# A change to a kernel

A Trainium2 kernel in raw Bass. Each change is traced through the code before it is run; then its result is given, and at the end why.

## The inputs

From the reference program:

~~~python
kernel_name = 'mk_audio_tower_d2_tok_audfeat768_r4_f1310f'
~~~

The reference program's inputs, by name, type and shape:

~~~text
x: float32 [16, 512, 192]
L0_tok_w_qkv: float32 [576, 192]
L0_tok_b_qkv: float32 [576]
L0_tok_w_proj: float32 [192, 192]
L0_tok_b_proj: float32 [192]
L0_attn_qkv_w: float32 [576, 192]
L0_attn_qkv_b: float32 [576]
L0_attn_qkv_B: float32 [576, 192]
L0_attn_proj_w: float32 [192, 192]
L0_attn_proj_b: float32 [192]
L0_attn_proj_B: float32 [192, 192]
L0_ffn_ln1_g: float32 [192]
L0_ffn_ln1_b: float32 [192]
L0_ffn_qkv_w: float32 [192, 576]
L0_ffn_proj_w: float32 [192, 192]
L0_ffn_proj_b: float32 [192]
L0_ffn_ln2_g: float32 [192]
L0_ffn_ln2_b: float32 [192]
L0_ffn_gate_w: float32 [192, 8]
L0_ffn_gate_b: float32 [8]
L0_ffn_w1: float32 [8, 192, 768]
L0_ffn_b1: float32 [8, 768]
L0_ffn_w2: float32 [8, 768, 192]
L0_ffn_b2: float32 [8, 192]
L1_attn_w_qkv: float32 [576, 192]
L1_attn_w_proj: float32 [192, 192]
L1_attn_b_proj: float32 [192]
L1_ffn_w1: float32 [768, 192]
L1_ffn_b1: float32 [768]
L1_ffn_w2: float32 [192, 768]
L1_ffn_b2: float32 [192]
~~~

## The kernel

This version passes the check below. Parts that the changes do not touch are left out, as marked.

~~~python
from contextlib import ExitStack
import numpy as np
import concourse.bass as bass
from concourse import mybir
from concourse.alu_op_type import AluOpType as ALU
ACT = mybir.ActivationFunctionType
F32 = mybir.dt.float32
BF16 = mybir.dt.bfloat16
I32 = mybir.dt.int32
U8 = mybir.dt.uint8
U32 = mybir.dt.uint32
X = mybir.AxisListType.X
P = 128
B = 16
N_IN = 512
C = 192
HEADS = 12
# ... lines 18 to 23 left out
EXPERTS = 8
HIDDEN = 768
HT = HIDDEN // P
T = B * P
TG = 512
NG = T // TG
LN_EPS = 1e-5
SCALE = float(HD) ** -0.5
# ... lines 32 to 34 left out
ROUND = 12582912.0
STREAMS = 2
SHARED = {
# ... lines 38 to 97 left out
def build(nc, x, packed, w1, w2, out):
    with ExitStack() as ctx:
        def sb(name, shape, dt=F32):
            return ctx.enter_context(nc.sbuf_tensor(name, shape, dt))
        sems = {}
        def shared(name):
# ... lines 104 to 106 left out
            part, _, stage = name.partition("_")
            parts = SHARED.get(stage, ())
# ... lines 109 to 114 left out
        def sem(name):
            name = shared(name)[0]
            if name not in sems:
                sems[name] = ctx.enter_context(nc.semaphore(name))
            return sems[name]
        ps = [ctx.enter_context(nc.psum_tensor(f"ps{s}", [P, 4, 512], F32)) for s in range(STREAMS)]
        consts = sb("consts", [P, PACKED])
        def const(name):
            at, rows, cols = OFFSET[name]
            return consts[0:rows, at:at + cols]
        def chunks(name):
            return const(name).rearrange("p (c n) -> p c n", c=2)
        ident = sb("ident", [P, P])
        identb = sb("identb", [P, P], BF16)
# ... lines 129 to 134 stand in the diff
        ARENA = 9984
        FFW_AT = STREAMS * ARENA
        FEAT_AT = FFW_AT + HT * T // 2
        X3_AT = FEAT_AT + 2 * T
        XQ_AT = X3_AT + B * C
        big = sb("big", [P, XQ_AT + T])
        arena = big[:, 0:FFW_AT].rearrange("p (s n) -> p s n", s=STREAMS)
# ... lines 142 to 167 left out
        def f_take(n, rows=P):
# ... lines 169 to 187 left out
        def tk_take(n, rows=P):
# ... lines 189 to 237 left out
        TILES = 2 * T // P + EXPERTS - 1
        ROW = 2 * C
# ... lines 240 to 242 left out
        EARLY = tuple(range(EXPERTS - 1, 2, -1))
        LATE = (2, 1, 0)
# ... lines 245 to 248 left out
        def e_up(e, k):
            return e_all[:, e, k * HIDDEN:(k + 1) * HIDDEN]
        def e_down(e):
            return e_all[:, e, CHUNKS * HIDDEN:W_ROW].rearrange("p (m z) -> p m z", m=HT)
        def stage_set(at, down_at, up_from):
            parts = [big[:, at + k * HIDDEN:at + (k + 1) * HIDDEN] for k in range(2)] + [up_from]
            return parts, down_at.rearrange("p (m n) -> p m n", m=HT)
        w_stage = [stage_set(XQ_AT, consts[:, HIDDEN:HIDDEN + HT * C], consts[:, 0:HIDDEN]),
                   stage_set(X3_AT, big[:, 4352:4352 + HT * C], big[:, X3_AT + 2 * HIDDEN:X3_AT + 3 * HIDDEN]),
                   stage_set(X3_AT, big[:, X3_AT + 3 * HIDDEN:X3_AT + 3 * HIDDEN + HT * C],
                             big[:, X3_AT + 2 * HIDDEN:X3_AT + 3 * HIDDEN])]
        IN_TOK = 3
        lists_at = XQ_AT + 2 * HIDDEN
        def lists(at, words):
            return big[:, lists_at + at:lists_at + at + words]
# ... lines 264 to 270 stand in the diff
        placed = temp(256, 256).rearrange("p (k b e) -> p k b e", k=2, b=B)
        places = temp(512, 128).rearrange("p (b e) -> p b e", b=B)
        place_f = temp(640, 32).rearrange("p (k b) -> p k b", k=2)
        place_i = temp(672, 32).bitcast(I32).rearrange("p (k b) -> p k b", k=2)
        tile_sums = [temp(704 + 12 * k, 12) for k in range(4)]
        upto = temp(256, TILES * EXPERTS).rearrange("p (i e) -> p i e", i=TILES)
        tile_f = temp(752, TILES)
        tile_e = temp(792, TILES).bitcast(I32)
        b1_parts = temp(832, P)[0:EXPERTS * HT, :].bitcast(BF16).rearrange("p (k n) -> p k n", k=2)
        row_parts = consts[:, 3072:3072 + B * ROW // 2].bitcast(BF16).rearrange("p (b n) -> p b n", b=B)
        e_he = [big[:, k * HIDDEN:(k + 1) * HIDDEN] for k in range(2)]
        e_hi, e_lo = ([big[:, 1536 + part * HIDDEN + k * HIDDEN // 2:1536 + part * HIDDEN + (k + 1) * HIDDEN // 2].bitcast(
            BF16) for k in range(2)] for part in range(2))
        e_x = [big[:, 3072 + 256 * k:3072 + 256 * k + 192].bitcast(BF16) for k in range(2)]
        e_xe = [big[:, 3264 + 256 * k:3264 + 256 * k + 64].bitcast(BF16) for k in range(2)]
# ... lines 286 to 302 stand in the diff
        def stores(k):
            return (TILES - k + 3) // 4
        L1_GROUPS = B // 2
# ... lines 306 to 322 left out
        def l1_take(n, rows=P):
# ... lines 324 to 375 left out
        def _(sp):
            pw_at = {name: OFFSET[name][0] for name in ("tok_pw", "at_pw", "ff_pw")}
            def load_consts(lo, hi, done):
                sp.dma_start(consts[:, lo:hi], packed[:, lo:hi]).then_inc(sem(done), 16)
            def load_spread(name, done):
# ... lines 381 to 385 left out
                sp.dma_start(spread(name)[HD:HD + 1, 0:C], packed[0:1, at + 2 * C:at + 3 * C]).then_inc(sem(done), 16)
            def load_qkv(name, done):
                at = OFFSET[name][0]
                for to, of, n in QKV_ORDER:
                    src = packed[:, at:at + 6 * C].rearrange("p (c n) -> p c n", c=2)[:, :, of:of + n]
                    sp.dma_start(f_weights(name)[:, :, to:to + n], src).then_inc(sem(done), 16)
            load_qkv("tok_w", "tok_consts_loaded")
            load_consts(OFFSET["tok_b"][0], pw_at["tok_pw"], "tok_consts_loaded")
            def load_x(n):
                if n >= 2:
                    sp.wait_ge(sem("tk_piece"), PIECES * (n - 1))
                sp.dma_start(tk_x[n % 2][0:HC], x[n]).then_inc(sem(f"tk_x{n % 2}"), 16)
            load_x(0)
            load_x(1)
            sp.wait_ge(sem("pw_zero"), 3)
            load_spread("tok_pw", "tk_pw")
            load_qkv("at_w", "consts_loaded")
            load_consts(OFFSET["at_b"][0], pw_at["at_pw"], "consts_loaded")
            load_qkv("ff_w", "consts_loaded")
# ... lines 405 to 413 stand in the diff
                sp.dma_start(a[0:HC, :], w1[e, :, 0, :]).then_inc(sem(done), 16)
                sp.dma_start(a[HC:P, :], w1[e, 0:32, 1, :]).then_inc(sem(done), 16)
                sp.dma_start(b[0:64, :], w1[e, 32:HC, 1, :]).then_inc(sem(done), 16)
                sp.dma_start(b[64:P, :], w1[e, 0:64, 0, :]).then_inc(sem(done), 16)
                sp.dma_start(c[0:32, :], w1[e, 64:HC, 0, :]).then_inc(sem(done), 16)
                sp.dma_start(c[32:P, :], w1[e, :, 1, :]).then_inc(sem(done), 16)
                sp.dma_start(down, w2[e]).then_inc(sem(done), 16)
# ... lines 421 to 423 left out
            for n, e in enumerate(EARLY):
                if 0 < n < IN_TOK:
                    sp.wait_ge(sem("w_early"), 7 * n)
                    load_expert(e, 2)
                elif n >= IN_TOK:
                    sp.wait_ge(sem("tk_proj"), B)
                    sp.wait_ge(sem("w_early"), 7 * n)
                    load_expert(e, 0)
            sp.wait_ge(sem("w_early"), 7 * len(EARLY))
            load_expert(LATE[0], 0)
            sp.wait_ge(sem("gate_xturned"), B)
            load_expert(LATE[1], 1)
            sp.wait_ge(sem("b1_parts"), 2)
            sp.dma_start(b1s.rearrange("k m n -> m k n"), b1_parts).then_inc(sem("b1_stored"), 16)
            sp.wait_ge(sem("b1_stored"), 16)
            sp.wait_ge(sem("w_zeros"), EXPERTS)
            for k in range(2):
                sp.dma_start(e_all[64 + 32 * k:65 + 32 * k, :, 4 * HIDDEN:5 * HIDDEN],
# ... lines 442 to 457 stand in the diff
                sp.wait_ge(sem("q_result_" + "dp"[g % 2]), g // 2 + 1)
                for w in range(WINDOWS):
                    sp.dma_start(out.rearrange("b (q w) c -> w q b c", w=WINDOWS)[w][:, 4 * g:4 * g + 4, :],
                                 hs[w * WQ:(w + 1) * WQ, 4 * g:4 * g + 4, :]).then_inc(sem("stored"), 16)
            sp.wait_ge(sem("stored"), 16 * WINDOWS * NG)
        flat_arena = arena[:, :, :].rearrange("p s n -> p (s n)")
        gelu_out = flat_arena[:, 0:HT * T].rearrange("p (m n) -> p m n", m=HT)
# ... lines 465 to 471 stand in the diff
        w1_s = flat_arena[:, q_end:q_end + HT * C].rearrange("p (m n) -> p m n", m=HT)
        w1_q = bf(q_end + HT * C, HT * C // 2).rearrange("p (m n) -> p m n", m=HT)
        q_end2 = q_end + HT * C + HT * C // 2
        csb = flat_arena[0:HC, q_end2:q_end2 + 2 * P].rearrange("p (c n) -> p c n", c=2)
        assert q_end2 + 2 * P <= STREAMS * ARENA
        oq = flat_arena[:, q_end:q_end + B * C].rearrange("p (b n) -> p b n", b=B)
        q_xn = big[:, 0:B * C].rearrange("p (b c) -> p b c", b=B)
# ... lines 479 to 487 left out
        def _(pool):
# ... lines 489 to 492 left out
            nc.gpsimd.memset(ident[:, :], 0.0).then_inc(sem("mask_zero"), 1)
# ... lines 494 to 500 left out
            for r in range(GROUPS):
                nc.gpsimd.affine_select(out=f_pick, in_=f_pick, compare_op=ALU.not_equal, fill=-1.0, base=-32 * r,
                                        pattern=[[-1, 4], [0, P]], channel_multiplier=1).then_inc(sem("f_ready"), 1)
                pool.wait_ge(sem("f_ready"), 9 + r)
            for m in (identb, ident):
                nc.gpsimd.affine_select(out=m[:, :], in_=m[:, :], compare_op=ALU.not_equal, fill=1.0, base=0,
                                        pattern=[[-1, P]], channel_multiplier=1).then_inc(sem("masks_ready"), 1)
            nc.gpsimd.memset(ones[:, :], 1.0).then_inc(sem("masks_ready"), 1)
            nc.gpsimd.iota(iota8[:, :], pattern=[[1, EXPERTS]], base=0, channel_multiplier=0,
                           allow_small_or_imprecise_dtypes=True).then_inc(sem("masks_ready"), 1)
            for k in range(3):
                nc.gpsimd.affine_select(out=pick[:, :, :], in_=pick[:, :, :], compare_op=ALU.not_equal, fill=1.0,
# ... lines 513 to 525 stand in the diff
                k = 2 if n < IN_TOK else 0
                parts, down = w_stage[k]
                if n == IN_TOK:
                    pool.wait_ge(sem("tk_proj"), B)
                pool.wait_ge(sem("w_stage0"), 16 * 7 * (n + 1))
                nc.gpsimd.memset(e_up(e, 4), 0.0).then_inc(sem("w_zeros"), 1)
                for k in range(3):
                    for half in range(2):
                        cols = slice(half * HIDDEN // 2, (half + 1) * HIDDEN // 2)
                        nc.gpsimd.tensor_copy(e_up(e, k)[:, cols], parts[k][:, cols]).then_inc(sem("w_hi"), 1)
                for m in range(0, HT, 2):
                    nc.gpsimd.tensor_copy(e_down(e)[:, m:m + 2, 0:C], down[:, m:m + 2, :]).then_inc(sem("w_hi"), 1)
                pool.wait_ge(sem("w_hi"), 9 * n + 9)
                pool.wait_ge(sem("w_zeros"), n + 1)
                for half in range(2):
                    cols = slice(half * HIDDEN // 2, (half + 1) * HIDDEN // 2)
                    nc.gpsimd.tensor_tensor(e_up(e, 3)[:, cols], parts[0][:, cols], e_up(e, 0)[:, cols],
                                            ALU.subtract).then_inc(sem("w_early"), 1)
                    nc.gpsimd.tensor_tensor(e_up(e, 4)[0:64, cols], parts[1][0:64, cols], e_up(e, 1)[0:64, cols],
                                            ALU.subtract).then_inc(sem("w_early"), 1)
# ... lines 546 to 565 stand in the diff
                if j >= 8:
                    pool.wait_ge(sem(f"m_taken{j % 8}"), 16 * (j // 8))
                nc.gpsimd.indirect_dma_start(
                    out=taken[j], out_offset=None, in_=ys,
                    in_offset=bass.IndirectOffsetOnAxis(ap=place_i[:, j % 2, j // 2:j // 2 + 1], axis=0)).then_inc(
                        sem(f"m_taken{j % 8}"), 16)
            pool.wait_ge(sem("moe_done"), 1)
            nc.gpsimd.memset(big[:, 14336:14336 + B * HEADS * 32], 0.0).then_inc(sem("a_zero"), 1)
            nc.gpsimd.memset(l1_vx[:, :, :, HD:HD + 1].rearrange("p b h o -> p (b h) o"), 1.0).then_inc(sem("a_ones"), 1)
            def kernel_lo(i):
                pool.wait_ge(*after("t_exp", i + 1))
                for k, part in enumerate((kernel32(i), kernel_part(i, 0))):
                    blocks = part.rearrange("p (h n) -> p h n", n=P)
                    nc.gpsimd.affine_select(out=blocks, in_=blocks, compare_op=ALU.not_equal, fill=0.0, base=0,
                                            pattern=[[0, HEADS], [-1, P]],
                                            channel_multiplier=1).then_inc(sem("t_masked"), 1)
                pool.wait_ge(*after("t_masked", 2 * i + 2))
                nc.gpsimd.tensor_tensor(kernel_part(i, 1), kernel32(i), kernel_part(i, 0),
                                        ALU.subtract).then_inc(sem("t_klo"), 1)
# ... lines 585 to 609 left out
        def act_turned_all(act, pre, dst, gain=None, bias=None):
            for t in range(0, B, 2):
                act.wait_ge(sem(f"{pre}_xturned"), t + 2)
                bank = ps[t // 8][0:HC, t % 8 // 2, :].rearrange("p (t c n) -> p c t n", t=2, c=2)
                for c in range(2):
# ... lines 615 to 617 left out
                    else:
                        last = nc.scalar.activation(to, bank[:, c], ACT.Identity, bias=bias[:, c:c + 1],
                                                    scale=gain[:, c:c + 1])
                last.then_inc(sem(f"{pre}_feat"), 1)
        @block.tensor
        def _(pe):
# ... lines 624 to 691 left out
            def tk_pv(u):
# ... lines 693 to 696 left out
                for banks in ((0, 1), (2,)):
                    pe.wait_ge(sem("tk_p"), GROUPS * u + banks[-1] + 1)
                    for w in range(WINDOWS):
                        for k in range(2):
                            for r in banks:
                                for par in range(2):
                                    v = HEADS // 2 * co + 2 * r + par
                                    at = r * TB + (2 * w + k) * P + par * WQ
                                    last = nc.tensor.matmul(
                                        out_tile(v)[:, w * WQ:(w + 1) * WQ], tk_ve[n % 2][:, 2 * w + k, head_at(v), :],
                                        f_pT[u % 2][:, at:at + WQ], start=(k == 0), stop=(k == 1),
                                        skip_group_check=True)
# ... lines 709 to 810 left out
            def f_turned_scores(u):
# ... lines 812 to 816 left out
                for slot in range(4):
# ... lines 818 to 822 left out
                    for r in range(GROUPS):
                        q, k = f_operands(u, 4 * r + slot)
                        last = nc.tensor.matmul(ps[1][:, r, cols], k, q, start=False, stop=True,
                                                skip_group_check=True)
# ... lines 827 to 852 left out
            for u in range(-1, U + 1):
# ... lines 854 to 868 left out
                if u + 1 < U:
                    f_turned_scores(u + 1)
                if piece is not None and ahead:
                    f_v_product(u + V_AHEAD)
            pe_turn_all(pe, "gate")
            pe.wait_ge(sem("gate_feat"), B // 2)
            nc.tensor.transpose(ps[0][0:EXPERTS * HT, 0, 3 * P:4 * P], const("b1"), ident[:, :]).then_inc(
                sem("b1_turned"), 1)
            for t in range(B):
                for c in range(2):
                    last = nc.tensor.matmul(ps[0][:, 0, t * EXPERTS:(t + 1) * EXPERTS],
                                            feat32[:, c, t * P:(t + 1) * P], chunks("gate_w")[:, c, :],
                                            start=(c == 0), stop=(c == 1))
            last.then_inc(sem("gate_logits"), 1)
            def turn_back(j):
                for s in range(2):
                    for c in range(2):
                        t = 2 * j + s
                        last = nc.tensor.transpose(turned_back(j)[:, s, c * HC:(c + 1) * HC],
                                                   feat32[:, c, t * P:(t + 1) * P], ident[0:HC, 0:HC])
                last.then_inc(sem("m_back"), 1)
# ... lines 890 to 914 stand in the diff
                    pe.wait_ge(sem("m_x"), i - 1)
                for c in range(3):
# ... lines 917 to 922 stand in the diff
                sides = (x[:, 0:P], x[:, P:2 * P], x[:, 2 * P:3 * P], x[:, 0:P], e_xe[i % 2])
                for half, cols in enumerate(M_HALVES):
                    if i >= 1:
                        pe.wait_ge(sem("m_gelu"), 2 * (i - 1) + half + 1)
                    for k, side in enumerate(sides):
# ... lines 928 to 940 left out
            def m_down(i, expert):
# ... lines 942 to 944 left out
                for m in range(HT):
# ... lines 946 to 948 left out
                    cols = slice(m * P, (m + 1) * P)
                    for part, n in ((e_hi, 2 * C), (e_lo, C)):
                        last = nc.tensor.matmul(o[:, 0:n], part[i % 2][:, cols], e_at(expert, at, n),
# ... lines 952 to 959 stand in the diff
            m_turn(0)
            m_turn(1)
            experts = {}
            for i in range(-1, TILES + 1):
                if i + 1 < TILES:
                    experts[i + 1] = pe.value_load(tile_e[0:1, i + 1:i + 2], min_val=0, max_val=EXPERTS - 1)
                if 0 <= i and i + 2 < TILES:
# ... lines 967 to 973 left out
            pe.wait_ge(sem("m_y"), TILES)
# ... lines 975 to 994 left out
            def a_product(u):
# ... lines 996 to 999 left out
                for part in range(2):
# ... lines 1001 to 1007 left out
                    last.then_inc(sem("a_" + "qv"[part] + "made"), 1)
# ... lines 1009 to 1215 left out
        def _(act):
# ... lines 1217 to 1231 left out
            def tk_exp(u):
                act.wait_ge(sem("tk_t"), u + 1)
                for r in range(GROUPS):
                    nc.scalar.activation(f_pT[u % 2][:, r * TB:(r + 1) * TB], ps[1][:, r, :], ACT.Exp,
                                         scale=SCALE).then_inc(sem("tk_p"), 1)
# ... lines 1237 to 1290 left out
            def f_take_v(w):
                act.wait_ge(sem("f_vmade"), w + 1)
                nc.scalar.activation(f_ve[w % (V_AHEAD + 1)][:, :, 0:HD], f_v_out(w).rearrange("p (h d) -> p h d", d=HD),
                                     ACT.Copy).then_inc(sem("f_v"), 1)
            def f_max_out(u):
                act.wait_ge(sem("f_mturned"), u + 1)
                nc.scalar.activation(f_mT[u % 2], ps[0][0:HC, 0, 0:P // 2].bitcast(BF16),
                                     ACT.Copy).then_inc(sem("f_mT"), 1)
            def f_exp(u):
                act.wait_ge(sem("f_t"), u + 1)
                for r in range(GROUPS):
                    nc.scalar.activation(f_pT[u % 2][:, r * TB:(r + 1) * TB], ps[1][:, r, :], ACT.Exp,
                                         scale=SCALE).then_inc(sem("f_p"), 1)
# ... lines 1304 to 1331 left out
            def row_hi(j):
                act.wait_ge(sem("m_back"), j + 1)
                nc.scalar.activation(row_parts[:, 2 * j:2 * j + 2, 0:C], turned_back(j), ACT.Copy).then_inc(
                    sem("m_rows_hi"), 1)
            def late_hi(n):
                parts, down = w_stage[n % 2]
                act.wait_ge(sem(f"w_stage{n % 2}"), 16 * 7 * ((len(EARLY) + 1, 1, len(EARLY) + 2)[n]))
# ... lines 1339 to 1355 stand in the diff
                for half, cols in enumerate(M_HALVES):
                    act.wait_ge(sem("m_up"), 2 * i + half + 1)
                    nc.scalar.activation(e_he[i % 2][:, cols], m_hidden(half), ACT.Gelu).then_inc(sem("m_gelu"), 1)
            def m_hi(i):
                if i >= 2:
                    act.wait_ge(sem("m_down"), i - 1)
                for half, cols in enumerate(M_HALVES):
# ... lines 1363 to 1365 left out
                    nc.scalar.activation(e_hi[i % 2][:, cols], m_turned_hidden(half), ACT.Copy).then_inc(sem("m_hi"), 1)
# ... lines 1367 to 1383 left out
            def a_qT_out(t):
                act.wait_ge(*after("a_qturned", t + 1))
                nc.scalar.activation(qT_all[:, :, t * P:(t + 1) * P], ps[1][:, t % 4, 0:GROUPS * P].rearrange(
                    "p (g n) -> p g n", g=GROUPS), ACT.Copy).then_inc(sem("a_qT"), 1)
# ... lines 1388 to 1402 left out
            def uT(g):
                act.wait_ge(*after("t_uturned", g + 1))
                nc.scalar.activation(uT_parts.rearrange("p s n -> p (s n)"),
                                     ps[1][0:4 * HEADS, 2, 0:P].bitcast(BF16), ACT.Copy).then_inc(sem("t_uT"), 1)
# ... lines 1407 to 1449 left out
            for g in range(NG):
                for m in range(HT):
                    k = g * HT + m
                    act.wait_ge(sem("q_up"), k + 1)
                    nc.scalar.activation(gelu_out[:, m, g * TG:(g + 1) * TG], ps[k % 8 // 4][:, k % 4, :],
                                         ACT.Gelu, bias=const("q_b1")[:, m:m + 1],
                                         scale=small[:, 48 + m:49 + m]).then_inc(sem("q_gelu"), 1)
            act.wait_ge(sem("q_hscale"), 1)
            for g in range(1, NG):
                part = gelu_out[:, :, g * TG:(g + 1) * TG]
# ... lines 1460 to 1467 left out
        def _(dve):
# ... lines 1469 to 1483 left out
            def link(ins):
                chain[0] += 1
                ins.then_inc(sem("dve_chain"), 1)
                dve.wait_ge(sem("dve_chain"), chain[0])
# ... lines 1488 to 1541 left out
            def f_take_x(w):
# ... lines 1543 to 1545 left out
                scale = rstd[:, t:t + 1] if w < B else twice_rstd[:, 1, t:t + 1]
# ... lines 1547 to 1605 left out
            def f_x3(t):
                if t == 0:
                    dve.wait_ge(sem("w_early"), 7 * IN_TOK)
                nc.vector.tensor_scalar(x3[:, t, :], hs[:, t, :], meanvar[:, t, 0:1], twice_rstd[:, 0, t:t + 1],
                                        ALU.subtract, ALU.mult).then_inc(sem("f_x3"), 1)
            def f_row_max(u):
                dve.wait_ge(sem("f_s"), u + 1)
                nc.vector.tensor_reduce(f_mx[u % 2].rearrange("p (r n) -> p r n", r=GROUPS)[:, :, 0:4], ps[0][:, 0:3, :].rearrange("p b n -> p (b n)").rearrange(
                    "p (k n) -> p k n", n=P), X, ALU.max).then_inc(sem("f_max"), 1)
# ... lines 1615 to 1617 left out
            def f_residual(u):
# ... lines 1619 to 1626 left out
                if u >= B:
                    nc.vector.tensor_tensor(hs[:, t, :], hs[:, t, :], row, ALU.add).then_inc(sem("ff_sum"), 1)
# ... lines 1629 to 1653 left out
                f_between(u)
            rstd_all("n3")
            def normalize_all(pre, src):
                for t in range(B):
# ... lines 1658 to 1663 stand in the diff
                                        sem("gate_logits_kept"), 1)
            dve.wait_ge(sem("gate_logits_kept"), 1)
            dve.wait_ge(sem("ff_sum"), B)
            for t in range(B):
                ins = nc.vector.max(top8[:, t, :], logits[:, t, :])
            link(ins)
            link(nc.vector.tensor_tensor(gw[:, :, 0:1], top8[:, :, 1:2], top8[:, :, 0:1], ALU.subtract))
            nc.vector.tensor_copy(gw[:, :, 3:4], gw[:, :, 0:1]).then_inc(sem("moe_gap"), 1)
            for t in range(B):
                ins = nc.vector.max_index(idx8[:, t, :], top8[:, t, :], logits[:, t, :])
            link(ins)
            link(nc.vector.tensor_copy(gidx[:, :, :], idx8[:, :, 0:2]))
            for k in range(2):
# ... lines 1677 to 1683 stand in the diff
                                         ALU.add))
            for src, dst, by in ((0, 1, 8), (1, 2, 16), (2, 1, 32)):
                link(nc.vector.tensor_tensor(shifted(ranks[dst], 0), shifted(ranks[src], 0), shifted(ranks[src], by),
# ... lines 1687 to 1689 left out
            def row_lo(j):
                dve.wait_ge(sem("m_rows_hi"), j + 1)
                nc.vector.tensor_tensor(row_parts[:, 2 * j:2 * j + 2, C:ROW], turned_back(j),
                                        row_parts[:, 2 * j:2 * j + 2, 0:C], ALU.subtract).then_inc(sem("m_rows"), 1)
# ... lines 1694 to 1701 left out
            link(nc.vector.tensor_scalar(sums(0), ps[0][:, 0, 2 * P:2 * P + EXPERTS], 1.0 / P, 0.494, ALU.mult, ALU.add))
            link(nc.vector.tensor_scalar(sums(0), sums(0), ROUND, ROUND, ALU.add, ALU.subtract))
            for k in range(3):
                link(nc.vector.tensor_tensor(sums(k + 1), sums(k), sums(k, 1 << k), ALU.add))
            link(nc.vector.scalar_tensor_tensor(out=places, in0=sums(3, 1).unsqueeze(1).to_broadcast([P, B, EXPERTS]),
                                                scalar=float(P), in1=ps[0][:, 0, P:2 * P].rearrange("p (b e) -> p b e", b=B),
                                                op0=ALU.mult, op1=ALU.add))
# ... lines 1709 to 1714 stand in the diff
                                         iota_tiles.unsqueeze(2).to_broadcast([P, TILES, EXPERTS]), ALU.is_le))
# ... lines 1716 to 1727 stand in the diff
            link(nc.vector.tensor_tensor(gw[:, :, 1:2], gw[:, :, 1:2], gw[:, :, 2:3], ALU.mult))
            nc.vector.tensor_tensor(cw[:, :, :], chosen[:, 0], gw[:, :, 2:3].to_broadcast([P, B, EXPERTS]), ALU.mult)
# ... lines 1730 to 1753 stand in the diff
                if i >= 2:
# ... lines 1755 to 1761 stand in the diff
                for half, cols in enumerate((slice(0, 4 * P), slice(4 * P, HIDDEN))):
                    dve.wait_ge(*after("m_hi", 2 * i + half + 1))
                    nc.vector.tensor_tensor(e_lo[i % 2][:, cols], m_turned_hidden(half), e_hi[i % 2][:, cols],
                                            ALU.subtract).then_inc(sem("m_lo"), 1)
# ... lines 1766 to 1849 left out
            def rescale(g, it):
                s, x, rest, parts = l1_s[g % 4], scale_of(g, 0), scale_of(g, 1), x_parts[g % 4]
# ... lines 1852 to 2038 left out
            for g in range(NG):
                part = gelu_out[:, :, g * TG:(g + 1) * TG]
# ... lines 2041 to 2072 left out
def kernel(**inputs):
# ... lines 2074 to 2080 left out
    parts = {
# ... lines 2082 to 2097 left out
    for name, (at, n, cols) in OFFSET.items():
# ... lines 2099 to 2110 left out
~~~

## The check

Each version is built for the chip and then run in the instruction-level simulator with its race detector on. The run must end, and the outputs must be finite and agree with the reference within bounds. A version can fail by a data race, a semaphore race, a deadlock, NaN or inf, wrong values, a read of memory that it has not written, or a refusal by the build. The simulator fills memory that was never written with NaN and refuses most reads of bytes that still belong to an earlier tile.

## Change 1, to the kernel above

~~~diff
--- before.py
+++ after.py
@@ -129,6 +129,8 @@
         ones = sb("ones", [P, P])
         pick = sb("pick", [4 * HEADS, HEADS, P], BF16)
         iota8 = sb("iota8", [P, EXPERTS])
+        iota_row = sb("iota_row", [P, P])
+        iota_p = sb("iota_p", [P, 1])
         hs = sb("hs", [P, B, C])
         logits = sb("logits", [P, B, EXPERTS])
         cw = sb("cw", [P, B, EXPERTS])
@@ -264,7 +266,7 @@
         below = lists(0, P // 2).bitcast(BF16)
         ones_b = lists(64, P // 2).bitcast(BF16)
         ranks = [lists(128 + 96 * k, 96).bitcast(BF16) for k in range(3)]
-        iota_tiles = lists(416, TILES)
+        iota_tiles = iota_row[:, 0:TILES]
         def temp(at, words):
             return consts[:, 1920 + at:1920 + at + words]
         chosen = temp(0, 256).rearrange("p (k b e) -> p k b e", k=2, b=B)
@@ -286,17 +288,28 @@
         e_row = [big[:, 3584 + 192 * k:3584 + 192 * (k + 1)].bitcast(BF16) for k in range(4)]
         e_y = [big[:, 32512 + C * k:32512 + C * (k + 1)] for k in range(4)]
         taken = [big[:, W_AT + C * k:W_AT + C * (k + 1)] for k in range(2 * B)]
-        xs = nc.dram_tensor("rows_dram", (TILES * P, ROW), BF16, kind="Internal").ap()
+        xs = nc.dram_tensor("rows_dram", (T, ROW), BF16, kind="Internal").ap()
         ys = nc.dram_tensor("results_dram", (TILES * P, C), F32, kind="Internal").ap()
         b1s = nc.dram_tensor("bias_dram", (2, EXPERTS * HT, P), BF16, kind="Internal").ap()
-        zero_row = big[:, 34560:34560 + ROW // 2].bitcast(BF16)
+        CHOICES = 2 * B
+        HOT = 8
+        slot_hot = big[:, X3_AT:X3_AT + CHOICES * P // 2].bitcast(BF16).rearrange("p (j n) -> p j n", j=CHOICES)
+        hot_words = CHOICES * TILES // 2
+        tile_hot_p = big[:, 4352:4352 + hot_words].bitcast(BF16).rearrange("p (j i) -> p j i", j=CHOICES)
+        tile_hot_t = big[:, X3_AT + 2048:X3_AT + 2048 + hot_words].bitcast(BF16).rearrange("p (j i) -> p j i", j=CHOICES)
+        place_tile, place_slot = temp(960, CHOICES), temp(992, CHOICES)
+        token_f, token_i = temp(1024, TILES), temp(1064, TILES).bitcast(I32)
+        FIRST_BIASED = 8
         M_HALVES = (slice(0, 4 * P), slice(4 * P, HIDDEN))
         def m_hidden(half):
             return ps[0][:, half, 0:(4 - 2 * half) * P]
         def m_x_out(i):
             return ps[0][:, 2 + i % 2, 0:ROW // 2].bitcast(BF16)
+        def m_bias_out(i):
+            return ps[0][:, 2 + i % 2, C:2 * C]
         def m_turned_hidden(half):
             return ps[1][:, half, 0:(4 - 2 * half) * P]
+        token_sums = ps[0][:, 0, 2 * P + 16:2 * P + 16 + 2 * TILES]
         def turned_back(j):
             bank = 1 + j % 7
             return ps[bank // 4][:, bank % 4, 0:2 * C].rearrange("p (s c) -> p s c", s=2)
@@ -405,9 +418,6 @@
             load_consts(OFFSET["ln1_g"][0], PACKED, "consts_loaded")
             load_spread("at_pw", "f_pw")
             load_spread("ff_pw", "f_pw")
-            sp.wait_ge(sem("m_zero"), 1)
-            sp.dma_start(xs.rearrange("(i p) n -> p i n", p=P),
-                         zero_row.unsqueeze(1).to_broadcast([P, TILES, ROW])).then_inc(sem("m_cleared"), 16)
             def load_expert(e, k):
                 (a, b, c), down = w_stage[k]
                 done = f"w_stage{k % 2}"
@@ -442,16 +452,11 @@
                              b1s[k:k + 1].rearrange("k (e m) n -> k e (m n)", e=EXPERTS)).then_inc(sem("b1_rows"), 16)
             sp.wait_ge(sem("w_late"), 1)
             load_expert(LATE[2], 0)
-            def load_rows(i):
-                if i >= 4:
-                    sp.wait_ge(sem("m_turned"), i - 3)
-                sp.dma_start(e_row[i % 4], xs[i * P:(i + 1) * P, :]).then_inc(sem(f"m_row{i % 4}"), 16)
-            sp.wait_ge(sem("m_sent"), 16 * 2 * B)
-            for i in range(4):
-                load_rows(i)
+            for j in range(B // 2):
+                sp.wait_ge(sem("m_rows"), j + 1)
+                sp.dma_start(xs.rearrange("(b p) n -> p b n", p=P)[:, 2 * j:2 * j + 2, :],
+                             row_parts[:, 2 * j:2 * j + 2, :]).then_inc(sem("m_kept"), 16)
             for i in range(TILES):
-                if i + 4 < TILES:
-                    load_rows(i + 4)
                 sp.wait_ge(sem("m_y"), i + 1)
                 sp.dma_start(ys[i * P:(i + 1) * P, :], e_y[i % 4]).then_inc(sem(f"m_stored{i % 4}"), 16)
             for g in range(NG):
@@ -465,7 +470,7 @@
         def bf(lo, words):
             return flat_arena[:, lo:lo + words].bitcast(BF16)
         feat32 = flat_arena[0:HC, 0:2 * T].rearrange("p (c n) -> p c n", c=2)
-        cwT = flat_arena[0:EXPERTS, 0:T]
+        cwT = big[0:EXPERTS, X3_AT:X3_AT + T]
         q_at = HT * T
         wq1T = bf(q_at, HT * P)[0:HC, :].rearrange("p (c n) -> p c n", c=2)
         q_end = q_at + HT * P + HT * C // 2
@@ -513,13 +518,14 @@
                                         base=-k, pattern=[[-4, HEADS], [0, P]],
                                         channel_multiplier=1).then_inc(sem("pick_ready"), 1)
                 pool.wait_ge(sem("pick_ready"), k + 1)
-            nc.gpsimd.memset(zero_row, 0.0).then_inc(sem("m_zero"), 1)
             nc.gpsimd.memset(ones_b, 1.0).then_inc(sem("m_lists"), 1)
             nc.gpsimd.memset(below, 1.0).then_inc(sem("m_lists"), 1)
             nc.gpsimd.memset(lists(128, 288), 0.0).then_inc(sem("m_lists"), 1)
-            nc.gpsimd.iota(iota_tiles, pattern=[[1, TILES]], base=0, channel_multiplier=0,
+            nc.gpsimd.iota(iota_row[:, :], pattern=[[1, P]], base=0, channel_multiplier=0,
                            allow_small_or_imprecise_dtypes=True).then_inc(sem("m_lists"), 1)
-            pool.wait_ge(sem("m_lists"), 4)
+            nc.gpsimd.iota(iota_p[:, :], pattern=[[0, 1]], base=0, channel_multiplier=1,
+                           allow_small_or_imprecise_dtypes=True).then_inc(sem("m_lists"), 1)
+            pool.wait_ge(sem("m_lists"), 5)
             nc.gpsimd.affine_select(out=below, in_=below, compare_op=ALU.is_gt, fill=0.0, base=0, pattern=[[1, P]],
                                     channel_multiplier=-1).then_inc(sem("m_lists"), 1)
             def split_expert(n, e):
@@ -546,20 +552,20 @@
                 for m in range(0, HT, 2):
                     nc.gpsimd.tensor_tensor(e_down(e)[:, m:m + 2, C:2 * C], down[:, m:m + 2, :],
                                             e_down(e)[:, m:m + 2, 0:C], ALU.subtract).then_inc(sem("w_early"), 1)
-            pool.wait_ge(sem("m_cleared"), 16)
             for n, e in enumerate(EARLY):
                 split_expert(n, e)
             pool.wait_ge(sem("f_out"), U)
             for e in LATE:
                 nc.gpsimd.memset(e_up(e, 4), 0.0).then_inc(sem("w_zeros"), 1)
-            pool.wait_ge(sem("m_places"), 1)
-            for t in range(B):
-                if t % 2 == 0:
-                    pool.wait_ge(sem("m_rows"), t // 2 + 1)
-                for k in range(2):
-                    nc.gpsimd.indirect_dma_start(
-                        out=xs, out_offset=bass.IndirectOffsetOnAxis(ap=place_i[:, k, t:t + 1], axis=0),
-                        in_=row_parts[:, t, :], in_offset=None).then_inc(sem("m_sent"), 16)
+            pool.wait_ge(sem("m_kept"), 16 * (B // 2))
+            pool.wait_ge(sem("m_tokens"), 1)
+            for i in range(TILES):
+                if i >= 4:
+                    pool.wait_ge(sem("m_turned"), i - 3)
+                nc.gpsimd.indirect_dma_start(
+                    out=e_row[i % 4], out_offset=None, in_=xs,
+                    in_offset=bass.IndirectOffsetOnAxis(ap=token_i[:, i:i + 1], axis=0)).then_inc(
+                        sem(f"m_row{i % 4}"), 16)
             for k in range(4):
                 pool.wait_ge(sem(f"m_stored{k}"), 16 * stores(k))
             for j in range(2 * B):
@@ -890,25 +896,27 @@
             for j in range(7):
                 turn_back(j)
             pe.wait_ge(sem("m_ranks"), 1)
-            pe.wait_ge(sem("m_lists"), 5)
+            pe.wait_ge(sem("m_lists"), 6)
             nc.tensor.matmul(ps[0][:, 0, P:2 * P], below, ranks[0][:, 64:192], start=True, stop=False)
             nc.tensor.matmul(ps[0][:, 0, P:2 * P], ones_b, ranks[2][:, 56:184], start=False, stop=True)
             nc.tensor.matmul(ps[0][:, 0, 2 * P:2 * P + EXPERTS], ones_b, ranks[2][:, 184:192], start=True,
                              stop=True).then_inc(sem("m_ranked"), 1)
             pe.wait_ge(sem("m_rows"), 1)
             turn_back(7)
+            pe.wait_ge(sem("m_hot_p"), 1)
+            for j in range(CHOICES):
+                if j % HOT == 0:
+                    pe.wait_ge(sem("m_slot_hot"), j // HOT + 2)
+                for part, hot in enumerate((tile_hot_t, tile_hot_p)):
+                    last = nc.tensor.matmul(token_sums[:, part * TILES:(part + 1) * TILES], slot_hot[:, j, :], hot[:, j, :],
+                                            start=(j == 0), stop=(j == CHOICES - 1), skip_group_check=True)
+            last.then_inc(sem("m_found"), 1)
             pe.wait_ge(sem("moe_cw"), 1)
             pe.wait_ge(sem("m_rows"), 8)
             for t in range(B):
                 last = nc.tensor.transpose(ps[1][0:EXPERTS, t // 4, (t % 4) * P:(t % 4 + 1) * P], cw[:, t, :],
                                            ident[:, :])
             last.then_inc(sem("moe_cwturned"), 1)
-            pe.wait_ge(sem("moe_cwT"), 1)
-            for t in range(B):
-                last = nc.tensor.matmul(ps[t // 8][:, t % 8 // 2, (t % 2) * C:(t % 2 + 1) * C],
-                                        cwT[:, t * P:(t + 1) * P], const("b2"), start=True, stop=True)
-                if t % 8 == 7:
-                    last.then_inc(sem("moe_bias2"), 1)
             def m_turn(i):
                 pe.wait_ge(sem(f"m_row{i % 4}"), 16 * (i // 4 + 1))
                 if i >= 2:
@@ -917,6 +925,10 @@
                     last = nc.tensor.transpose(m_x_out(i)[:, c * P:(c + 1) * P], e_row[i % 4][:, c * P:(c + 1) * P],
                                                identb[:, :])
                 last.then_inc(sem("m_turned"), 1)
+                t = i - FIRST_BIASED
+                if 0 <= t < B:
+                    nc.tensor.matmul(m_bias_out(i), cwT[:, t * P:(t + 1) * P], const("b2"), start=True,
+                                     stop=True).then_inc(sem("m_biased"), 1)
             def m_up(i, expert):
                 pe.wait_ge(sem("m_x"), i + 1)
                 x = e_x[i % 2]
@@ -952,8 +964,9 @@
                                                 start=(m == 0 and part is e_hi), stop=(m == HT - 1),
                                                 skip_group_check=True)
                 last.then_inc(sem("m_down"), 1)
-            pe.wait_ge(sem("moe_b2_added"), 2)
+            pe.wait_ge(sem("moe_cwT"), 1)
             pe.wait_ge(sem("m_tiles"), 1)
+            pe.wait_ge(sem("m_tokens"), 1)
             pe.wait_ge(sem("w_early"), 7 * len(EARLY))
             pe.wait_ge(sem("w_late"), len(LATE))
             pe.wait_ge(sem("b1_rows"), 32)
@@ -1339,17 +1352,20 @@
                 for k in range(3):
                     nc.scalar.activation(e_up(LATE[n], k), parts[k], ACT.Copy)
                 nc.scalar.activation(e_down(LATE[n])[:, :, 0:C], down, ACT.Copy).then_inc(sem("w_late_hi"), 1)
+            late_hi(0)
+            late_hi(1)
             for j in range(7):
                 row_hi(j)
             act.wait_ge(sem("moe_gap"), 1)
             nc.scalar.activation(gw[:, :, 1:2], gw[:, :, 3:4], ACT.Exp).then_inc(sem("moe_gapexp"), 1)
+            late_hi(2)
             row_hi(7)
-            late_hi(0)
+            act.wait_ge(sem("m_tile_hot"), 1)
+            act.wait_ge(sem("m_lists"), 6)
+            nc.scalar.activation(tile_hot_p, tile_hot_t, ACT.Copy, scale=iota_p[:, 0:1]).then_inc(sem("m_hot_p"), 1)
             act.wait_ge(sem("moe_cwturned"), 1)
             nc.scalar.activation(cwT, ps[1][0:EXPERTS, :, :].rearrange("p b n -> p (b n)"),
                                  ACT.Copy).then_inc(sem("moe_cwT"), 1)
-            late_hi(1)
-            late_hi(2)
             def m_gelu(i):
                 if i >= 2:
                     act.wait_ge(*after("m_hturned", 2 * (i - 1)))
@@ -1658,6 +1674,23 @@
                     nc.vector.tensor_scalar(x3[:, t, :], src[:, t, :], meanvar[:, t, 0:1], rstd[:, t:t + 1],
                                             ALU.subtract, ALU.mult).then_inc(sem(f"{pre}_xn"), 1)
             normalize_all("gate", x3)
+            def late_lo(n):
+                parts, down = w_stage[n % 2]
+                e = LATE[n]
+                dve.wait_ge(sem("w_late_hi"), n + 1)
+                dve.wait_ge(sem("w_zeros"), len(EARLY) + n + 1)
+                nc.vector.tensor_tensor(e_up(e, 3), parts[0], e_up(e, 0), ALU.subtract)
+                nc.vector.tensor_tensor(e_up(e, 4)[0:64, :], parts[1][0:64, :], e_up(e, 1)[0:64, :], ALU.subtract)
+                nc.vector.tensor_tensor(e_down(e)[:, :, C:2 * C], down, e_down(e)[:, :, 0:C], ALU.subtract).then_inc(
+                    sem("w_late"), 1)
+            dve.wait_ge(sem("b1_turned"), 1)
+            b1_rows = ps[0][0:EXPERTS * HT, 0, 3 * P:4 * P]
+            nc.vector.tensor_copy(b1_parts[:, 0, :], b1_rows).then_inc(sem("b1_parts"), 1)
+            dve.wait_ge(sem("b1_parts"), 1)
+            nc.vector.tensor_tensor(b1_parts[:, 1, :], b1_rows, b1_parts[:, 0, :], ALU.subtract).then_inc(
+                sem("b1_parts"), 1)
+            late_lo(0)
+            late_lo(1)
             dve.wait_ge(sem("gate_logits"), 1)
             nc.vector.tensor_tensor(logits[:, :, :], ps[0][:, 0, 0:B * EXPERTS].rearrange("p (b e) -> p b e", b=B),
                                     const("gate_b").unsqueeze(1).to_broadcast([P, B, EXPERTS]), ALU.add).then_inc(
@@ -1677,7 +1710,7 @@
                 ins = nc.vector.tensor_tensor(chosen[:, k], iota8[:, :].unsqueeze(1).to_broadcast([P, B, EXPERTS]),
                                               gidx[:, :, k:k + 1].to_broadcast([P, B, EXPERTS]), ALU.is_equal)
             link(ins)
-            dve.wait_ge(sem("m_lists"), 5)
+            dve.wait_ge(sem("m_lists"), 6)
             def shifted(v, by):
                 return v[:, 64 - by:192 - by]
             link(nc.vector.tensor_tensor(shifted(ranks[0], 0).rearrange("p (b e) -> p b e", b=B), chosen[:, 0], chosen[:, 1],
@@ -1709,6 +1742,25 @@
             link(nc.vector.tensor_tensor(placed, chosen, places.unsqueeze(1).to_broadcast([P, 2, B, EXPERTS]), ALU.mult))
             link(nc.vector.tensor_reduce(place_f, placed, X, ALU.add))
             nc.vector.tensor_copy(place_i, place_f).then_inc(sem("m_places"), 1)
+            flat_place = place_f.rearrange("p k b -> p (k b)")
+            link(nc.vector.tensor_scalar(place_tile, flat_place, 1.0 / P, -63.5 / P, ALU.mult, ALU.add))
+            link(nc.vector.tensor_scalar(place_tile, place_tile, ROUND, ROUND, ALU.add, ALU.subtract))
+            link(nc.vector.scalar_tensor_tensor(out=place_slot, in0=place_tile, scalar=-float(P), in1=flat_place,
+                                                op0=ALU.mult, op1=ALU.add))
+            nc.vector.tensor_tensor(tile_hot_t, iota_tiles.unsqueeze(1).to_broadcast([P, CHOICES, TILES]),
+                                    place_tile.unsqueeze(2).to_broadcast([P, CHOICES, TILES]), ALU.is_equal).then_inc(
+                                        sem("m_tile_hot"), 1)
+            for j in range(0, CHOICES, HOT):
+                nc.vector.tensor_tensor(slot_hot[:, j:j + HOT, :], iota_row[:, :].unsqueeze(1).to_broadcast([P, HOT, P]),
+                                        place_slot[:, j:j + HOT].unsqueeze(2).to_broadcast([P, HOT, P]),
+                                        ALU.is_equal).then_inc(sem("m_slot_hot"), 1)
+                if j == 0:
+                    dve.wait_ge(sem("m_hot_p"), 1)
+                    nc.vector.scalar_tensor_tensor(
+                        out=tile_hot_t.rearrange("p (k b) i -> p k b i", k=2),
+                        in0=tile_hot_t.rearrange("p (k b) i -> p k b i", k=2), scalar=float(P),
+                        in1=iota_row[:, 0:B].unsqueeze(1).unsqueeze(3).to_broadcast([P, 2, B, TILES]), op0=ALU.mult,
+                        op1=ALU.mult).then_inc(sem("m_slot_hot"), 1)
             for j in range(4, 8):
                 row_lo(j)
             link(nc.vector.tensor_tensor(upto, sums(3).unsqueeze(1).to_broadcast([P, TILES, EXPERTS]),
@@ -1716,12 +1768,6 @@
             link(nc.vector.tensor_reduce(tile_f, upto, X, ALU.add))
             link(nc.vector.tensor_scalar(tile_f, tile_f, float(EXPERTS - 1), None, ALU.min))
             nc.vector.tensor_copy(tile_e, tile_f).then_inc(sem("m_tiles"), 1)
-            dve.wait_ge(sem("b1_turned"), 1)
-            b1_rows = ps[0][0:EXPERTS * HT, 0, 3 * P:4 * P]
-            nc.vector.tensor_copy(b1_parts[:, 0, :], b1_rows).then_inc(sem("b1_parts"), 1)
-            dve.wait_ge(sem("b1_parts"), 1)
-            nc.vector.tensor_tensor(b1_parts[:, 1, :], b1_rows, b1_parts[:, 0, :], ALU.subtract).then_inc(
-                sem("b1_parts"), 1)
             dve.wait_ge(sem("moe_gapexp"), 1)
             link(nc.vector.tensor_scalar(gw[:, :, 2:3], gw[:, :, 1:2], 1.0, None, ALU.add))
             link(nc.vector.reciprocal(gw[:, :, 2:3], gw[:, :, 2:3]))
@@ -1730,24 +1776,11 @@
             link(nc.vector.tensor_tensor(logits[:, :, :], chosen[:, 1], gw[:, :, 1:2].to_broadcast([P, B, EXPERTS]),
                                          ALU.mult))
             nc.vector.tensor_tensor(cw[:, :, :], cw[:, :, :], logits[:, :, :], ALU.add).then_inc(sem("moe_cw"), 1)
-            def late_lo(n):
-                parts, down = w_stage[n % 2]
-                e = LATE[n]
-                dve.wait_ge(sem("w_late_hi"), n + 1)
-                dve.wait_ge(sem("w_zeros"), len(EARLY) + n + 1)
-                nc.vector.tensor_tensor(e_up(e, 3), parts[0], e_up(e, 0), ALU.subtract)
-                nc.vector.tensor_tensor(e_up(e, 4)[0:64, :], parts[1][0:64, :], e_up(e, 1)[0:64, :], ALU.subtract)
-                nc.vector.tensor_tensor(e_down(e)[:, :, C:2 * C], down, e_down(e)[:, :, 0:C], ALU.subtract).then_inc(
-                    sem("w_late"), 1)
-            late_lo(0)
-            for half in range(2):
-                dve.wait_ge(sem("moe_bias2"), half + 1)
-                rows = hs[:, half * 8:(half + 1) * 8, :].rearrange("p (b t) c -> p b (t c)", t=2)
-                nc.vector.tensor_tensor(rows, rows, ps[half][:, :, 0:2 * C], ALU.add).then_inc(
-                    sem("moe_b2_added"), 1)
+            dve.wait_ge(sem("m_found"), 1)
+            link(nc.vector.tensor_reduce(token_f, token_sums.rearrange("p (k i) -> p i k", k=2), X, ALU.add))
+            nc.vector.tensor_copy(token_i, token_f).then_inc(sem("m_tokens"), 1)
             for k in range(2):
                 nc.vector.memset(e_xe[k][64:P, :], 1.0)
-            late_lo(1)
             late_lo(2)
             def m_x(i):
                 dve.wait_ge(sem("m_turned"), i + 1)
@@ -1755,7 +1788,12 @@
                     dve.wait_ge(sem("m_up"), 2 * (i - 1))
                 rows = m_x_out(i)
                 nc.vector.tensor_copy(e_x[i % 2], rows)
-                nc.vector.tensor_copy(e_xe[i % 2][0:64, :], rows[0:64, P:2 * P]).then_inc(sem("m_x"), 1)
+                last = nc.vector.tensor_copy(e_xe[i % 2][0:64, :], rows[0:64, P:2 * P])
+                t = i - FIRST_BIASED
+                if 0 <= t < B:
+                    dve.wait_ge(sem("m_biased"), t + 1)
+                    last = nc.vector.tensor_tensor(hs[:, t, :], hs[:, t, :], m_bias_out(i), ALU.add)
+                last.then_inc(sem("m_x"), 1)
             def m_lo(i):
                 if i >= 2:
                     dve.wait_ge(sem("m_down"), i - 1)
~~~

### Trace

1. Hunks in order.
- New SBUF tensors `iota_row` [P,P] and `iota_p` [P,1].
- `iota_tiles` becomes a slice of `iota_row`.
- `xs` shrinks to T rows, and `zero_row` goes. New views are `slot_hot`, `tile_hot_p`, `tile_hot_t`, `place_tile`, `place_slot`, `token_f`, `token_i`, `m_bias_out` and `token_sums`.
- SP: the clearing of `xs` and `load_rows` go. Eight stores of `row_parts` raise `m_kept`.
- `cwT` moves to `big` at X3_AT.
- Pool: `m_lists` now reaches 6. The scatter becomes a gather into `e_row`.
- PE: token matmuls raise `m_found`. The bias matmuls move into `m_turn` and raise `m_biased`.
- ACT: `late_hi` moves up, and `tile_hot_p` is new.
- DVE: the b1 split and `late_lo(0)`, `late_lo(1)` move before the `gate_logits` wait. One-hot lists, `m_tokens` and the bias add inside `m_x` are new.

2. Numbers. TILES = 39. FFW_AT = 19968, FEAT_AT = 26112, X3_AT = 30208, XQ_AT = 33280, and `big` ends at 35328. `slot_hot` is 30208..32256, `tile_hot_t` 32256..32880 and `tile_hot_p` 4352..4976. Stage 1 holds 30208..32512 and 4352..5504. The new temps end at 1920 + 1103 = 3023, below `row_parts` at 3072. Whether a constant sits in 2880..3023 depends on OFFSET, which is left out.

3. Do the new lists overwrite stage 1 while LATE[1] is being split? `late_lo(1)` waits `w_late_hi >= 2` for ACT's reads, and DVE's later waits on its own increments (`gate_logits_kept`, `link`) cover its own, so both readers are done before DVE reaches `tile_hot_t`. ACT writes `tile_hot_p` after `m_tile_hot`, which follows `late_lo(1)` on the DVE queue. This is ordered.

4. Does `cwT` (30208..32256) overwrite `slot_hot` too early? PE issues the cw transposes after the token matmuls, and matmuls complete in program order. `moe_cwturned` therefore follows the last read of `slot_hot`. `e_y` starts at 32512, clear of `cwT`.

5. `m_lists`: three memsets and two iotas make 5, and the select makes 6. PE, ACT and DVE ask for 6. `m_slot_hot`: first block 1, in-place scaling 2, then 3, 4, 5. PE asks 2 at j=0, 3 at j=8 and 5 at j=24. The counts agree, and the scaling waits `m_hot_p`, so ACT has read the unscaled list.

6. Token arithmetic. place = 0 gives -0.496, rounded to 0; place = 127 gives 0.496, also 0; place = 128 gives 0.504, rounded to 1. The slot is place - 128*tile. The sums give 128*b + p, matching `"(b p) n -> p b n"`. All values in the three lists are exact in BF16. Empty slots get token 0, a valid row, and their results are not taken.

7. Two accumulation groups are open in bank 0: at j=0 the start of part 1 clears the written-bits of part 0. Is a contribution lost? At j=1 part 0 overwrites instead of adding. What it drops is the j=0 product of `tile_hot_t`, scaled by `iota_row[0] = 0`. The dropped value is zero. Part 1 starts last and keeps its sum. Columns 272..350 stay below b1 at 384.

8. Deadlock. PE turns back 7 after `m_rows >= 1`; ACT does `late_hi(2)`, `row_hi(7)` and `tile_hot_p`; DVE waits `m_hot_p` before `row_lo(4)`. `late_hi(2)` needs load LATE[2], which needs `b1_parts` 2, `w_zeros` 8 and `w_late` 1, all raised before DVE's `gate_logits` wait. None of them needs ACT's later work. `m_kept` needs `m_rows` 8, which needs no gather. The chain ends.

9. Gather. Pool waits `m_kept` 128 and `m_tokens`. For i=4 it waits `m_turned >= 1`; for i=38, 35. Slots are i%4, so the row is free. `e_row` (3584..4352) overlaps `feat32`, but `m_rows` 8 implies every `turn_back` is done.

10. The moved b1 read. PE runs `nc.tensor.transpose(ps[0][0:EXPERTS * HT, 0, 3 * P:4 * P], ...)`, raises `b1_turned`, and goes straight into 32 gate matmuls on `ps[0][:, 0, t * EXPERTS:...]`, the same bank 0, all partitions. DVE now does `dve.wait_ge(sem("b1_turned"), 1)` and then `tensor_copy(b1_parts[:, 0, :], b1_rows)` out of bank 0, partitions 0..47. Is anything between them? PE has no wait between transpose and matmuls, and DVE waits `gate_logits` only after `late_lo(1)`. Formerly the read followed `gate_logits` and `m_ranked`. The bytes differ (columns 384..511 against 0..127), but the Trainium skill's PSUM page states that a TensorE write and a VectorE read in one bank and quadrant collide even at disjoint columns, and that the guard must be by bank.

11. The same pattern recurs in the tile loop. For i = 8..23 `m_turn` raises `m_turned` on the last transpose, then writes `m_bias_out(i)` in bank 2 + i%2. DVE's `m_x` waits `m_turned >= i + 1` and copies `m_x_out(i)` from that bank before its `m_biased` wait. For i=8 this is bank 2: PE writes columns 192..383 while DVE reads 0..191. Nothing orders these either. The later add of `m_bias_out` is ordered by `m_biased`, and reuse of the bank by `m_x`.

12. Operands. `activation(..., ACT.Copy, scale=iota_p[:, 0:1])` has a [P,1] fp32 pointer, which the engine takes. The scaling's `in1` has three free dims. SBUF grows by 516 bytes; the total cannot be formed because PACKED is left out.

13. Weighing. Values, counts and byte lifetimes hold. What remains are two unordered same-bank PE-write and DVE-read pairs, b1 first and the bias second. The b1 pair is unordered on every schedule. The doubt is whether the detector judges by bank or by byte. By bank, the forecast is a bank conflict at the b1 copy; by byte, the version would go through.

Verdict before the run: it fails with a data race (chance of passing: 50 in 100).

### Result

The version was refused by the build.

~~~text
AssertionError: scalar_tensor_tensor: in1 lowers to [[128, 128], [0, 2], [1, 16], [0, 39]], which has 3 free dimensions of more than one element; the compiler back end takes at most two besides the partition dimension (contiguous dimensions merge: slice or rearrange the operand so that they do, or issue one scalar_tensor_tensor per outer index) (the compiler back end: "ScalarTensorTensor instruction requires 2D or 3D inputs")
  line 2146, in kernel: build(nc, *args, out)
  line 1483, in build: @block.vector
  line 1759, in _: nc.vector.scalar_tensor_tensor(
~~~

## Trying a fix

The message says that `in1` of a `scalar_tensor_tensor` lowers to [[128, 128], [0, 2], [1, 16], [0, 39]], three free dimensions where two are allowed. The added in-place scaling of `tile_hot_t` broadcasts `iota_row[:, 0:B]` to `[P, 2, B, TILES]`, and no neighbouring pair merges. Step 12 took that as legal. One instruction per choice keeps the factor 128*b. Behind it stands a second refusal: `nc.semaphore` pops from an empty set at `m_added`. The change drops 5 names (`m_zero`, `m_cleared`, `m_sent`, `moe_bias2`, `moe_b2_added`) and adds 7. Saving two brings the number back to that of the passing kernel. `m_slot_hot` can carry `m_tile_hot` and `m_tokens`, all raised by DVE in order, and `m_biased` can carry `m_found`, both raised by PE. `m_places` has lost its only printed waiter and can go.

~~~diff
--- before.py
+++ after.py
@@ -559,5 +559,5 @@
                 nc.gpsimd.memset(e_up(e, 4), 0.0).then_inc(sem("w_zeros"), 1)
             pool.wait_ge(sem("m_kept"), 16 * (B // 2))
-            pool.wait_ge(sem("m_tokens"), 1)
+            pool.wait_ge(sem("m_slot_hot"), CHOICES // HOT + 3)
             for i in range(TILES):
                 if i >= 4:
@@ -907,9 +907,9 @@
             for j in range(CHOICES):
                 if j % HOT == 0:
-                    pe.wait_ge(sem("m_slot_hot"), j // HOT + 2)
+                    pe.wait_ge(sem("m_slot_hot"), j // HOT + 3)
                 for part, hot in enumerate((tile_hot_t, tile_hot_p)):
                     last = nc.tensor.matmul(token_sums[:, part * TILES:(part + 1) * TILES], slot_hot[:, j, :], hot[:, j, :],
                                             start=(j == 0), stop=(j == CHOICES - 1), skip_group_check=True)
-            last.then_inc(sem("m_found"), 1)
+            last.then_inc(sem("m_biased"), 1)
             pe.wait_ge(sem("moe_cw"), 1)
             pe.wait_ge(sem("m_rows"), 8)
@@ -967,5 +967,5 @@
             pe.wait_ge(sem("moe_cwT"), 1)
             pe.wait_ge(sem("m_tiles"), 1)
-            pe.wait_ge(sem("m_tokens"), 1)
+            pe.wait_ge(sem("m_slot_hot"), CHOICES // HOT + 3)
             pe.wait_ge(sem("w_early"), 7 * len(EARLY))
             pe.wait_ge(sem("w_late"), len(LATE))
@@ -1361,5 +1361,5 @@
             late_hi(2)
             row_hi(7)
-            act.wait_ge(sem("m_tile_hot"), 1)
+            act.wait_ge(sem("m_slot_hot"), 1)
             act.wait_ge(sem("m_lists"), 6)
             nc.scalar.activation(tile_hot_p, tile_hot_t, ACT.Copy, scale=iota_p[:, 0:1]).then_inc(sem("m_hot_p"), 1)
@@ -1742,5 +1742,5 @@
             link(nc.vector.tensor_tensor(placed, chosen, places.unsqueeze(1).to_broadcast([P, 2, B, EXPERTS]), ALU.mult))
             link(nc.vector.tensor_reduce(place_f, placed, X, ALU.add))
-            nc.vector.tensor_copy(place_i, place_f).then_inc(sem("m_places"), 1)
+            nc.vector.tensor_copy(place_i, place_f)
             flat_place = place_f.rearrange("p k b -> p (k b)")
             link(nc.vector.tensor_scalar(place_tile, flat_place, 1.0 / P, -63.5 / P, ALU.mult, ALU.add))
@@ -1750,5 +1750,5 @@
             nc.vector.tensor_tensor(tile_hot_t, iota_tiles.unsqueeze(1).to_broadcast([P, CHOICES, TILES]),
                                     place_tile.unsqueeze(2).to_broadcast([P, CHOICES, TILES]), ALU.is_equal).then_inc(
-                                        sem("m_tile_hot"), 1)
+                                        sem("m_slot_hot"), 1)
             for j in range(0, CHOICES, HOT):
                 nc.vector.tensor_tensor(slot_hot[:, j:j + HOT, :], iota_row[:, :].unsqueeze(1).to_broadcast([P, HOT, P]),
@@ -1757,9 +1757,11 @@
                 if j == 0:
                     dve.wait_ge(sem("m_hot_p"), 1)
-                    nc.vector.scalar_tensor_tensor(
-                        out=tile_hot_t.rearrange("p (k b) i -> p k b i", k=2),
-                        in0=tile_hot_t.rearrange("p (k b) i -> p k b i", k=2), scalar=float(P),
-                        in1=iota_row[:, 0:B].unsqueeze(1).unsqueeze(3).to_broadcast([P, 2, B, TILES]), op0=ALU.mult,
-                        op1=ALU.mult).then_inc(sem("m_slot_hot"), 1)
+                    for k in range(2):
+                        of_choice = tile_hot_t[:, k * B:(k + 1) * B, :]
+                        last = nc.vector.scalar_tensor_tensor(
+                            out=of_choice, in0=of_choice, scalar=float(P),
+                            in1=iota_row[:, 0:B].unsqueeze(2).to_broadcast([P, B, TILES]), op0=ALU.mult,
+                            op1=ALU.mult)
+                    last.then_inc(sem("m_slot_hot"), 1)
             for j in range(4, 8):
                 row_lo(j)
@@ -1777,7 +1779,7 @@
                                          ALU.mult))
             nc.vector.tensor_tensor(cw[:, :, :], cw[:, :, :], logits[:, :, :], ALU.add).then_inc(sem("moe_cw"), 1)
-            dve.wait_ge(sem("m_found"), 1)
+            dve.wait_ge(sem("m_biased"), 1)
             link(nc.vector.tensor_reduce(token_f, token_sums.rearrange("p (k i) -> p i k", k=2), X, ALU.add))
-            nc.vector.tensor_copy(token_i, token_f).then_inc(sem("m_tokens"), 1)
+            nc.vector.tensor_copy(token_i, token_f).then_inc(sem("m_slot_hot"), 1)
             for k in range(2):
                 nc.vector.memset(e_xe[k][64:P, :], 1.0)
@@ -1792,5 +1794,5 @@
                 t = i - FIRST_BIASED
                 if 0 <= t < B:
-                    dve.wait_ge(sem("m_biased"), t + 1)
+                    dve.wait_ge(sem("m_biased"), t + 2)
                     last = nc.vector.tensor_tensor(hs[:, t, :], hs[:, t, :], m_bias_out(i), ALU.add)
                 last.then_inc(sem("m_x"), 1)
~~~

Each `in1` now has two free dimensions. Seven new names shrink to four and `m_places` goes, two fewer than before the change, unless a dropped name was shared. `m_slot_hot` counts: list 1, first block 2, scaling 3, blocks 4 to 6, tokens 7; PE asks 3 to 6, then 7. `m_biased` counts tokens 1, biases 2 to 17. The risk is a left-out waiter on `m_places`, or the same-bank pairs of steps 10 and 11, if the detector judges by bank. Chance of passing: 68 in 100.

The patched version failed with a data race.

~~~text
PsumBankConflict: PSUM bank conflict (core 0): DVE READ(ps0) and the earlier PE WRITE(ps0) both use PSUM bank 0, partitions 0-31, and nothing orders them: the earlier instruction is PE instruction #3915 and engine DVE is only synchronized with PE instructions through #3905. Two engines may not access one 2048-byte PSUM bank within the same 32-partition quadrant at the same time, reads included and whether or not their bytes overlap (here partitions 0-127 on PE and 0-47 on DVE): the bank is one single-ported RAM per partition and the hardware does not arbitrate. On trn2 the NEFF runs to completion and NRT reports TRAINIUM_NC_ERROR_TYPE_PSUM_COLLISION (NRT_EXEC_COMPLETED_WITH_ERR, code 1004), a colliding read can return corrupted data and a colliding Activation or DVE write is mostly dropped; measured for every pairing of a PE write, an Activation read or write and a DVE read or write in one block, clean across quadrants and across banks. Order the two with a semaphore wait, or put them on different banks. (neuron-cc's scheduler fences such pairs, in a pass concourse does not run; Tile
~~~

### A second try, on top of the first

The run shows both refusals of the first try gone and a third fault behind them. Step 10 found it: in the message's bank 0, PE wrote partitions 0-127 with the gate matmuls (#3915), while DVE, synchronized through #3905, read the 48 rows of `b1_rows` (0-47). The message is cut at its end. The read has to follow `gate_logits`. Moved behind `gate_logits_kept`, it also stands after the reads of `gate_w` and `gate_b`, and PE's next write to bank 0 waits for `m_ranks`, raised later by DVE. The same slip, step 11's pair, is in `m_turn`: `m_turned` rises before the bias matmul writes the bank that `m_x` reads. Raising it on the last PE instruction of the tile closes that, and the per-tile `m_biased` then has no use.

~~~diff
--- before.py
+++ after.py
@@ -925,9 +925,9 @@
                     last = nc.tensor.transpose(m_x_out(i)[:, c * P:(c + 1) * P], e_row[i % 4][:, c * P:(c + 1) * P],
                                                identb[:, :])
-                last.then_inc(sem("m_turned"), 1)
                 t = i - FIRST_BIASED
                 if 0 <= t < B:
-                    nc.tensor.matmul(m_bias_out(i), cwT[:, t * P:(t + 1) * P], const("b2"), start=True,
-                                     stop=True).then_inc(sem("m_biased"), 1)
+                    last = nc.tensor.matmul(m_bias_out(i), cwT[:, t * P:(t + 1) * P], const("b2"), start=True,
+                                            stop=True)
+                last.then_inc(sem("m_turned"), 1)
             def m_up(i, expert):
                 pe.wait_ge(sem("m_x"), i + 1)
@@ -1684,10 +1684,4 @@
                 nc.vector.tensor_tensor(e_down(e)[:, :, C:2 * C], down, e_down(e)[:, :, 0:C], ALU.subtract).then_inc(
                     sem("w_late"), 1)
-            dve.wait_ge(sem("b1_turned"), 1)
-            b1_rows = ps[0][0:EXPERTS * HT, 0, 3 * P:4 * P]
-            nc.vector.tensor_copy(b1_parts[:, 0, :], b1_rows).then_inc(sem("b1_parts"), 1)
-            dve.wait_ge(sem("b1_parts"), 1)
-            nc.vector.tensor_tensor(b1_parts[:, 1, :], b1_rows, b1_parts[:, 0, :], ALU.subtract).then_inc(
-                sem("b1_parts"), 1)
             late_lo(0)
             late_lo(1)
@@ -1697,4 +1691,10 @@
                                         sem("gate_logits_kept"), 1)
             dve.wait_ge(sem("gate_logits_kept"), 1)
+            dve.wait_ge(sem("b1_turned"), 1)
+            b1_rows = ps[0][0:EXPERTS * HT, 0, 3 * P:4 * P]
+            nc.vector.tensor_copy(b1_parts[:, 0, :], b1_rows).then_inc(sem("b1_parts"), 1)
+            dve.wait_ge(sem("b1_parts"), 1)
+            nc.vector.tensor_tensor(b1_parts[:, 1, :], b1_rows, b1_parts[:, 0, :], ALU.subtract).then_inc(
+                sem("b1_parts"), 1)
             dve.wait_ge(sem("ff_sum"), B)
             for t in range(B):
@@ -1794,5 +1794,4 @@
                 t = i - FIRST_BIASED
                 if 0 <= t < B:
-                    dve.wait_ge(sem("m_biased"), t + 2)
                     last = nc.vector.tensor_tensor(hs[:, t, :], hs[:, t, :], m_bias_out(i), ALU.add)
                 last.then_inc(sem("m_x"), 1)
~~~

DVE now reads bank 0 after the last gate matmul, and in the tile loop it reads bank 2 + i%2 after the bias matmul; the next write there waits for `m_x`. SP's wait for `b1_parts` ends later, but load LATE[2] is needed only after `moe_gap`, which DVE raises after the split, so no circle forms. `m_biased` keeps its count of 1. What remains is a constant in columns 2880 to 3023, or a race in left-out lines that this conflict hid. Chance of passing: 77 in 100.

The patched version passed the check.

The passing run clears the bank conflict at the b1 read; the patched version was not run on a chip. The patch cures it. The `m_turn` hunk had no run of its own. For `i` = 8..23 it makes the copies of `m_x` and Pool's refill wait for the bias matmul. "the last PE instruction of the tile" is the last of `m_turn`; `m_up` and `m_down` follow. PE could instead wait for `b1_parts` before the gate matmuls, provided that neither `gate_w` nor `gate_b` lies in columns 2752 to 2879, which `b1_parts` overwrites; the left-out OFFSET decides that. Dropping `m_places` guessed that no left-out line waits for it; no printed run shows the refusal at `m_added`.

## Why change 1 failed

The first rule comes from the builder: `scalar_tensor_tensor` takes at most two free dimensions of more than one element after contiguous ones merge. `out` and `in0` are split the same way as the broadcast operand, but they merge. The call that fills `places` has a broadcast of B by EXPERTS, two free dimensions, and was always legal.

The second rule is a budget: of the 256 hardware semaphores on the core some are reserved, and each new name passed to `sem` takes one of the rest unless `shared` maps it to another that is already in `sems`. The printed lines do not give the total in use.

The third is the PSUM page's rule that step 10 cites, and the detector judges by bank and quadrant. Before the change, the b1 read stood behind `gate_logits`, and the bias matmuls and their adds were ordered by `moe_bias2` and `moe_b2_added`, ahead of the tile loop.

On a chip. The build refuses this version, so no program exists and nothing reaches a chip.

The trace in hindsight. Step 12 reached the refused line and passed over it: "The scaling's `in1` has three free dims." It recorded the fact and never asked whether `scalar_tensor_tensor` may take three, nor whether the dims merge. Step 13 then ranked only faults of a run, though a build refusal is met before any of them.

Step 1 named four of the seven new semaphores and steps 3 and 5 the other three, and no step set them against the ones that went.

Step 10 was right: once the build went through, the check stopped at exactly this pair, which settles step 13's doubt in favour of the bank. The forecast of a data race therefore named a real fault that stood behind the refusals. Step 11's pair follows from the same rule, but no run stopped at it; the patched version orders both.

Step 8 says that `w_zeros` 8 is raised before DVE's `gate_logits` wait. `late_lo(1)` asks for 7 only, and nothing ahead of that wait makes DVE wait for the eighth; it comes from Pool and needs none of DVE's or ACT's later work, so the conclusion stands. In the patched version `b1_parts` is raised after that wait, and the chain still ends.

To carry over. When a change adds a `scalar_tensor_tensor`, write out each operand's step and count pairs, merge the contiguous ones, and check that at most two free dimensions remain; then count the semaphore names added against those dropped, and last order any two PSUM accesses of different engines that share a bank and a quadrant, whichever bytes they touch.
